# Two graph layers: adjacency-weighted attention, then normalised graph convolution, with pre-layernorm

A Trainium2 kernel in Tile, and a series of changes to it. Each change is traced through the code, then its result is given.

The kernel handles 64 graphs as 32 pairs and keeps each pair's features in `x_tiles[p]`, where both residual additions are made in place. `merge_query_key` and `bias_terms` fold the query and key weights and biases into `m_set`, `gb`, `c_all` and `s0`, and `seven_products` forms each 2-by-2 block matrix product from seven block products in three PSUM tiles. `attend` applies `Exp`, multiplies by the transposed adjacency and divides by a row sum that comes from a ones column in `v`; `convolve` does the second layer. Matmuls and transposes run on the tensor engine, and evacuation and elementwise work is split over the scalar, vector and GpSimd engines. The framework derives the waits from the order in which reads and writes are traced, pool tags with a fixed number of slots reuse the memory, and `tc.issue_after` places some blocks behind a chosen instruction on that instruction's engine.

## The reference

~~~python
import numpy as np
import jax
import jax.numpy as jnp
def _softmax(x, axis=-1):
    return jax.nn.softmax(x, axis=axis)
def _gelu(x):
    return jax.nn.gelu(x, approximate=True)
def _silu(x):
    return jax.nn.silu(x)
def _sigmoid(x):
    return jax.nn.sigmoid(x)
def _layernorm(x, axis=-1, eps=1e-5):
    m = jnp.mean(x, axis=axis, keepdims=True)
    v = jnp.var(x, axis=axis, keepdims=True)
    return (x - m) / jnp.sqrt(v + eps)
def _scatter_add(tgt, idx, src, axis=0):
    return tgt.at[idx].add(src)
def _segment_sum(src, seg, n):
    return jax.ops.segment_sum(src, seg, n)
kernel_name = 'mk_adj_preln_d2_adj_512_bb5bd6'
def setup_inputs(seed: int = 0):
    np.random.seed(seed)
    _w = jnp.asarray
    def _rec_inputs():
        import jax
        import jax.numpy as jnp
        _gk = jax.random.key(seed)
        x = 7.22e-05 + 1 * jax.random.normal(jax.random.fold_in(_gk, 1), (64, 256, 512), jnp.float32)
        _w = (1.0 + jnp.arange(256, dtype=jnp.float32)) ** -0.5
        _w = _w / _w.mean()
        _pij = jnp.clip(0.0625 * _w[:, None] * _w[None, :], 0.0, 1.0)
        _a = jax.random.uniform(jax.random.fold_in(_gk, 2), (64, 256, 256)) < _pij
        _a = jnp.logical_or(_a, jnp.swapaxes(_a, -1, -2))
        _a = jnp.logical_or(_a, jnp.eye(256, dtype=bool))
        _af = _a.astype(jnp.float32)
        _af = _af * jax.random.uniform(jax.random.fold_in(_gk, 3), (64, 256, 256), jnp.float32, 0.05, 1)
        adj = _af
        return x, adj
    x, adj = _rec_inputs()
    def _L0_gnn_setup():
        import jax, jax.numpy as jnp
        import numpy as np
        B, N, D = (8, 2048, 512)
        key = jax.random.key(seed)
        ks = jax.random.split(key, 8)
        scale = 0.5 / np.sqrt(D)
        x = jax.random.normal(ks[0], (B, N, D), dtype=jnp.float32)
        adj = jax.random.uniform(ks[1], (B, N, N), dtype=jnp.float32)
        Wq_w = jax.random.normal(ks[2], (D, D), dtype=jnp.float32) * scale
        Wk_w = jax.random.normal(ks[3], (D, D), dtype=jnp.float32) * scale
        Wv_w = jax.random.normal(ks[4], (D, D), dtype=jnp.float32) * scale
        Wq_b = jnp.zeros((D,), dtype=jnp.float32)
        Wk_b = jnp.zeros((D,), dtype=jnp.float32)
        Wv_b = jnp.zeros((D,), dtype=jnp.float32)
        return {'x': x, 'adj': adj, 'Wq_w': Wq_w, 'Wq_b': Wq_b, 'Wk_w': Wk_w, 'Wk_b': Wk_b, 'Wv_w': Wv_w, 'Wv_b': Wv_b}
    _L0_gnn_all = _L0_gnn_setup()
    _L0_gnn_in = {k: v for k, v in _L0_gnn_all.items() if k in ('Wq_w', 'Wq_b', 'Wk_w', 'Wk_b', 'Wv_w', 'Wv_b', )}
    del _L0_gnn_all
    def _L1_gnn_setup():
        import jax, jax.numpy as jnp
        import numpy as np
        B, N, F_IN, F_OUT = (8, 2048, 512, 512)
        key = jax.random.key(seed)
        k1, k2, k3, k4 = jax.random.split(key, 4)
        X = jax.random.normal(k1, (B, N, F_IN), dtype=jnp.float32)
        A = jax.random.uniform(k2, (B, N, N), dtype=jnp.float32)
        bound = 1.0 / np.sqrt(F_IN)
        W = jax.random.uniform(k3, (F_IN, F_OUT), dtype=jnp.float32, minval=-bound, maxval=bound)
        b = jax.random.uniform(k4, (F_OUT,), dtype=jnp.float32, minval=-bound, maxval=bound)
        return {'X': X, 'A': A, 'W': W, 'b': b}
    _L1_gnn_all = _L1_gnn_setup()
    _L1_gnn_in = {k: v for k, v in _L1_gnn_all.items() if k in ('W', 'b', )}
    del _L1_gnn_all
    return {
        "x": x,
        "adj": adj,
        "L0_gnn_Wq_w": _L0_gnn_in["Wq_w"],
        "L0_gnn_Wq_b": _L0_gnn_in["Wq_b"],
        "L0_gnn_Wk_w": _L0_gnn_in["Wk_w"],
        "L0_gnn_Wk_b": _L0_gnn_in["Wk_b"],
        "L0_gnn_Wv_w": _L0_gnn_in["Wv_w"],
        "L0_gnn_Wv_b": _L0_gnn_in["Wv_b"],
        "L1_gnn_W": _L1_gnn_in["W"],
        "L1_gnn_b": _L1_gnn_in["b"],
    }
def reference(x, adj, L0_gnn_Wq_w, L0_gnn_Wq_b, L0_gnn_Wk_w, L0_gnn_Wk_b, L0_gnn_Wv_w, L0_gnn_Wv_b, L1_gnn_W, L1_gnn_b):
    import jax
    import jax.numpy as jnp
    def _L0_gnn_ref(x, adj, Wq_w, Wq_b, Wk_w, Wk_b, Wv_w, Wv_b):
        import jax, jax.numpy as jnp
        import numpy as np
        B, N, D = (8, 2048, 512)
        query = jnp.einsum('bnd,od->bno', x, Wq_w) + Wq_b
        keyt = jnp.einsum('bnd,od->bno', x, Wk_w) + Wk_b
        value = jnp.einsum('bnd,od->bno', x, Wv_w) + Wv_b
        weight = jnp.einsum('bqd,bkd->bqk', query, keyt)
        weight = adj * jnp.exp(weight)
        weight = weight / jnp.sum(weight, axis=2, keepdims=True)
        return jnp.einsum('bqk,bkd->bqd', weight, value)
    def _L1_gnn_ref(X, A, W, b):
        import jax, jax.numpy as jnp
        import numpy as np
        B, N, F_IN, F_OUT = (8, 2048, 512, 512)
        A_hat = A + jnp.eye(A.shape[-1], dtype=A.dtype)
        d_inv_sqrt = A_hat.sum(axis=-1) ** (-0.5)
        L = A_hat * d_inv_sqrt[:, :, None] * d_inv_sqrt[:, None, :]
        x = X @ W + b
        return jnp.einsum('bij,bjf->bif', L, x)
    h = jnp.maximum(_layernorm(x, axis=-1), 0.0)
    x = x + _L0_gnn_ref(h, adj, L0_gnn_Wq_w, L0_gnn_Wq_b, L0_gnn_Wk_w, L0_gnn_Wk_b, L0_gnn_Wv_w, L0_gnn_Wv_b)
    h = jnp.maximum(_layernorm(x, axis=-1), 0.0)
    x = x + _L1_gnn_ref(h, adj, L1_gnn_W, L1_gnn_b)
    return x
_drawn_inputs = setup_inputs
def setup_inputs(seed=0):
    import zlib
    import numpy as np
    out = dict(_drawn_inputs(seed))
    spreads = {'L0_gnn_Wq_b': (0.0, 0.1), 'L0_gnn_Wk_b': (0.0, 0.1), 'L0_gnn_Wv_b': (0.0, 0.1)}
    factors = {}
    for name, (base, spread) in spreads.items():
        noise = np.random.default_rng([zlib.crc32(name.encode()), seed]).standard_normal(out[name].shape)
        drawn = base * np.exp(spread * noise) if base else spread * noise
        out[name] = jnp.asarray(drawn.astype(out[name].dtype))
    for name, factor in factors.items():
        out[name] = (out[name] * factor).astype(out[name].dtype)
    return out
~~~

## The kernel

This version passes the check below.

~~~python
from contextlib import ExitStack
import concourse.bass as bass
import concourse.tile as tile
from concourse import mybir
from concourse.bass import ts
from concourse.masks import make_identity
from concourse._compat import with_exitstack
F32 = mybir.dt.float32
AF = mybir.ActivationFunctionType
ALU = mybir.AluOpType
AX = mybir.AxisListType
@with_exitstack
def kernel_body(
    ctx: ExitStack,
    tc: tile.TileContext,
    x: bass.AP,
    adj: bass.AP,
    wq: bass.AP,
    bq: bass.AP,
    wk: bass.AP,
    bk: bass.AP,
    wv: bass.AP,
    bv: bass.AP,
    w1: bass.AP,
    b1: bass.AP,
    out: bass.AP,
):
    nc = tc.nc
    P = 128
    B, N, D = x.shape
    G = 2
    NP = B // G
    NB = N // P
    TB = G * NB
    NT = G * N
    DC = D // P
    HD = D // 2
    EPS = 1e-5
    A11, A12, A22, S1, S2, S3, S4 = range(7)
    const = ctx.enter_context(tc.tile_pool(name="const", bufs=1))
    xp = ctx.enter_context(tc.tile_pool(name="xp", bufs=4))
    ap = ctx.enter_context(tc.tile_pool(name="ap", bufs=3))
    p1 = ctx.enter_context(tc.tile_pool(name="p1", bufs=1))
    p2 = ctx.enter_context(tc.tile_pool(name="p2", bufs=2))
    sm = ctx.enter_context(tc.tile_pool(name="sm", bufs=4))
    dr = ctx.enter_context(tc.tile_pool(name="dr", bufs=2, space=bass.MemoryType.DRAM))
    ps_t = ctx.enter_context(tc.tile_pool(name="ps_t", bufs=2, space=bass.MemoryType.PSUM))
    ps_m = ctx.enter_context(tc.tile_pool(name="ps_m", bufs=6, space=bass.MemoryType.PSUM))
    x_tiles, a_tiles = {}, {}
    def load_x(p):
        x_tiles[p] = xp.tile([P, TB, D], F32, tag="x", name=f"x_{p}")
        nc.sync.dma_start(
            x_tiles[p], x[G * p : G * p + G].rearrange("g (nb p) d -> p (g nb) d", p=P)
        )
    def load_a(p):
        a_tiles[p] = ap.tile([P, TB, N], F32, tag="a", name=f"a_{p}")
        nc.sync.dma_start(
            a_tiles[p], adj[G * p : G * p + G].rearrange("g (nb p) k -> p (g nb) k", p=P)
        )
    wk_rows = p1.tile([P, DC, D], F32, tag="gT", name="wk_rows")
    wq_rows = p1.tile([P, DC, D], F32, tag="yS", name="wq_rows")
    wv_rows = p2.tile([P, DC, D], F32, tag="hT", name="wv_rows")
    w1_set = const.tile([P, 7, 2, HD], F32, tag="w1", name="w1_set")
    w1_21 = p1.tile([P, 2, HD], F32, tag="wT", name="w1_21")
    bqT = const.tile([P, DC], F32, tag="bqT", name="bqT")
    bkT = const.tile([P, DC], F32, tag="bkT", name="bkT")
    bv_all = const.tile([P, D], F32, tag="bv", name="bv_all")
    b1_all = const.tile([P, D], F32, tag="b1", name="b1_all")
    nc.gpsimd.dma_start(bqT, bq.rearrange("(c p) -> p c", p=P))
    nc.gpsimd.dma_start(bkT, bk.rearrange("(c p) -> p c", p=P))
    for half in range(2):
        cols = slice(half * HD, (half + 1) * HD)
        nc.sync.dma_start(
            wk_rows[:, :, cols], wk[:, cols].rearrange("(c p) d -> p c d", p=P)
        )
        nc.scalar.dma_start(
            wq_rows[:, :, cols], wq[:, cols].rearrange("(c p) d -> p c d", p=P)
        )
    load_x(0)
    nc.scalar.dma_start(wv_rows, wv.rearrange("(c p) d -> p c d", p=P))
    load_a(0)
    load_x(1)
    load_a(1)
    ident = const.tile([P, P], F32, tag="ident", name="ident")
    make_identity(nc, ident)
    ones_sq = const.tile([P, P], F32, tag="ones_sq", name="ones_sq")
    nc.gpsimd.memset(ones_sq, 1.0)
    minus_half = const.tile([P, TB], F32, tag="mhalf", name="minus_half")
    nc.gpsimd.memset(minus_half, -0.5)
    v = const.tile([P, TB, D + 1], F32, tag="v", name="v")
    nc.gpsimd.memset(v[:, :, HD : HD + 1], 1.0)
    nc.gpsimd.dma_start(bv_all, bv.partition_broadcast(P))
    w1_view = w1.rearrange("(j t p) (i f) -> i j p t f", p=P, t=2, f=HD)
    nc.gpsimd.dma_start(w1_set[:, A11], w1_view[0, 0])
    nc.gpsimd.dma_start(w1_set[:, A12], w1_view[0, 1])
    nc.gpsimd.dma_start(w1_21, w1_view[1, 0])
    nc.gpsimd.dma_start(w1_set[:, A22], w1_view[1, 1])
    nc.gpsimd.dma_start(b1_all, b1.partition_broadcast(P))
    m_set = const.tile([P, 7, 2, HD], F32, tag="m", name="m_set")
    v_set = const.tile([P, 7, 2, HD], F32, tag="wv", name="v_set")
    gb = const.tile([P, DC], F32, tag="gb", name="gb")
    c_all = const.tile([P, D], F32, tag="c", name="c_all")
    s0 = const.tile([P, 1], F32, tag="s0", name="s0")
    sub, add, mult = ALU.subtract, ALU.add, ALU.mult
    def weight_sums(w, w21):
        nc.vector.tensor_tensor(w[:, S1], w21, w[:, A22], add)
        nc.vector.tensor_tensor(w[:, S2], w[:, S1], w[:, A11], sub)
        nc.vector.tensor_tensor(w[:, S3], w[:, A11], w21, sub)
        nc.vector.tensor_tensor(w[:, S4], w[:, A12], w[:, S2], sub)
    def half_of(w, w21, i, j):
        return w21 if (i, j) == (1, 0) else w[:, (A11, A12, None, A22)[2 * i + j]]
    def merge_query_key():
        m21 = p1.tile([P, 2, HD], F32, tag="A1", name="m21")
        for half, dcs in ((0, (0, 1)), (1, (0, 1)), (0, (2, 3)), (1, (2, 3))):
            for dc in dcs:
                pm = ps_m.tile([P, HD], F32, tag="pm", name=f"pm_mT_{dc}_{half}")
                for oc in range(DC):
                    nc.tensor.matmul(
                        pm,
                        wk_rows[:, oc, ts(dc, P)],
                        wq_rows[:, oc, ts(half, HD)],
                        start=oc == 0,
                        stop=oc == DC - 1,
                    )
                copy = nc.scalar.copy if dc < 2 else nc.vector.tensor_copy
                copy(half_of(m_set, m21, half, dc // 2)[:, dc % 2, :], pm)
        weight_sums(m_set, m21)
    def bias_terms():
        pc = ps_m.tile([P, DC + 1], F32, tag="pm", name="pc_gb")
        for dc in range(DC):
            for oc in range(DC):
                nc.tensor.matmul(
                    pc[:, dc : dc + 1],
                    wq_rows[:, oc, ts(dc, P)],
                    bkT[:, oc : oc + 1],
                    start=oc == 0,
                    stop=oc == DC - 1,
                )
        nc.vector.tensor_copy(gb, pc[:, 0:DC])
        bb = const.tile([P, DC], F32, tag="bb", name="bb")
        nc.vector.tensor_tensor(bb, bqT, bkT, mult)
        bs = const.tile([P, 1], F32, tag="bs", name="bs")
        nc.vector.tensor_reduce(bs, bb, AX.X, add)
        pc = ps_m.tile([P, 1], F32, tag="pm", name="pc_s0")
        nc.tensor.matmul(pc, ones_sq, bs, start=True, stop=True)
        nc.vector.tensor_copy(s0, pc)
        bq_sq = p1.tile([P, DC, P], F32, tag="U2", name="bq_sq")
        pc = ps_m.tile([P, D], F32, tag="pm", name="pc_c")
        for oc in range(DC):
            nc.vector.tensor_scalar(bq_sq[:, oc, :], ones_sq, bqT[:, oc : oc + 1], None, mult)
            nc.tensor.matmul(
                pc, bq_sq[:, oc, :], wk_rows[:, oc, :], start=oc == 0, stop=oc == DC - 1
            )
        nc.scalar.copy(c_all, pc)
    def transpose_value_weight():
        v21 = p1.tile([P, 2, HD], F32, tag="U3", name="v21")
        for dc in range(DC):
            pt = ps_t.tile([P, DC, P], F32, tag="pt", name=f"pt_wv_{dc}")
            for oc in range(DC):
                nc.tensor.transpose(pt[:, oc, :], wv_rows[:, oc, ts(dc, P)], ident)
            flat = pt.rearrange("p c o -> p (c o)")
            for half in range(2):
                nc.vector.tensor_copy(
                    half_of(v_set, v21, half, dc // 2)[:, dc % 2, :], flat[:, ts(half, HD)]
                )
        weight_sums(v_set, v21)
    def inverse_root(src, plus, name):
        s = sm.tile([P, TB], F32, tag="ir_s", name=f"irs_{name}")
        nc.gpsimd.tensor_scalar(s, src, plus, None, add)
        r = sm.tile([P, TB], F32, tag="ir_r", name=f"irr_{name}")
        nc.gpsimd.tensor_tensor(r, s, minus_half, ALU.pow)
        return r
    def scale_offset(p, name, scale=None):
        xt = x_tiles[p]
        mv = sm.tile([P, TB, 2], F32, tag="mv", name=f"mv_{name}")
        for t in range(TB):
            st = sm.tile([P, 6], F32, tag="st", name=f"st_{name}_{t}")
            nc.vector.bn_stats(st, xt[:, t, :])
            nc.vector.bn_aggr(mv[:, t, :], st)
        rd = inverse_root(mv[:, :, 1], EPS, name)
        if scale is not None:
            rs = sm.tile([P, TB], F32, tag="rs", name=f"rs_{name}")
            nc.gpsimd.tensor_tensor(rs, rd, scale, mult)
            rd = rs
        nm = sm.tile([P, TB], F32, tag="nm", name=f"nm_{name}")
        nc.gpsimd.tensor_scalar(nm, mv[:, :, 0], -1.0, None, mult)
        nb = sm.tile([P, TB], F32, tag="nb", name=f"nb_{name}")
        nc.gpsimd.tensor_tensor(nb, nm, rd, mult)
        return rd, nb
    def normed(p, name, rd, nb):
        h = p2.tile([P, TB, D], F32, tag="h", name=f"h_{name}")
        for t in range(TB):
            nc.scalar.activation(
                h[:, t, :],
                x_tiles[p][:, t, :],
                AF.Relu,
                bias=nb[:, t : t + 1],
                scale=rd[:, t : t + 1],
            )
        return h
    def key_terms(p, h):
        acc = sm.tile([P, TB], F32, tag="ka", name=f"ka_{p}")
        scratch = p1.tile([P, D], F32, tag="scratch", name=f"hc_{p}")
        for t in range(TB):
            nc.vector.scalar_tensor_tensor(
                scratch, h[:, t, :], 1.0, c_all, mult, mult, accum_out=acc[:, t : t + 1]
            )
        ks = sm.tile([P, TB], F32, tag="ks", name=f"ks_{p}")
        nc.vector.tensor_scalar(ks, acc, s0[:, 0:1], None, add)
        return ks
    def transposed_features(p, h):
        hT = p2.tile([P, DC, NT], F32, tag="hT", name=f"hT_{p}")
        for t in (0, 1, 2, 3) if p == 0 else (2, 3, 0, 1):
            pt = ps_t.tile([P, DC, P], F32, tag="pt", name=f"pt_h_{p}_{t}")
            for dc in range(DC):
                nc.tensor.transpose(pt[:, dc, :], h[:, t, ts(dc, P)], ident)
            nc.scalar.copy(hT[:, :, ts(t, P)], pt)
        b11, b12 = hT[:, 0:2, 0:N], hT[:, 0:2, N:NT]
        b21, b22 = hT[:, 2:4, 0:N], hT[:, 2:4, N:NT]
        hS = p1.tile([P, 4, 2, N], F32, tag="hS", name=f"hS_{p}")
        t1, t2, t3, t4 = (hS[:, i] for i in range(4))
        eng = nc.vector if p == 0 else nc.gpsimd
        eng.tensor_tensor(t1, b12, b11, sub)
        eng.tensor_tensor(t2, b22, t1, sub)
        eng.tensor_tensor(t3, b22, b12, sub)
        eng.tensor_tensor(t4, b21, t2, sub)
        return hT, (b11, b21, b22, t1, t2, t3, t4)
    def seven_products(name, w, parts, weight_moves, first, u2, c11, u3, c22, c21, c12):
        b11, b21, b22, t1, t2, t3, t4 = parts
        banks = {}
        def product(bank, which, part, start):
            if start:
                banks[bank] = ps_m.tile([P, 2, HD], F32, tag="pm", name=f"pm_{name}_{bank}")
            for r in range(2):
                for dt in range(2):
                    left, right = w[:, which, dt, :], part[:, dt, :]
                    if weight_moves:
                        left, right = right, left
                    nc.tensor.matmul(
                        banks[bank][:, r, :],
                        left[:, ts(r, P)],
                        right,
                        start=start and r == 0 and dt == 0,
                        stop=r == 1 and dt == 1,
                        skip_group_check=True,
                    )
            return banks[bank]
        first(product(0, A11, b11, True))
        u2(product(1, S2, t2, True))
        c11(product(0, A12, b21, False))
        u3(product(1, S3, t3, False))
        c22(product(2, S1, t1, True))
        c21(product(1, A22, t4, False))
        return c12(product(2, S4, b22, False))
    def temp(tag, name):
        return p1.tile([P, 2, HD], F32, tag=tag, name=f"{tag}_{name}")
    def key_side(p, parts, then):
        gT = p1.tile([P, DC, NT], F32, tag="gT", name=f"gT_{p}")
        a1, a2, s2, s3 = (temp(tag, f"g{p}") for tag in ("A1", "A2", "U2", "U3"))
        def biased(dst, pm, half):
            for r in range(2):
                last = nc.scalar.activation(
                    dst[:, r, :],
                    pm[:, r, :],
                    AF.Identity,
                    bias=gb[:, 2 * half + r : 2 * half + r + 1],
                )
            return last
        def first(pm):
            biased(a1, pm, 0)
            last = biased(a2, pm, 1)
            with tc.issue_after(last.ins):
                then()
        def block(i, g):
            return gT[:, 2 * i : 2 * i + 2, ts(g, N)]
        last = seven_products(
            f"g_{p}",
            m_set,
            parts,
            False,
            first=first,
            u2=lambda pm: nc.vector.tensor_tensor(s2, pm, a1, add),
            c11=lambda pm: biased(block(0, 0), pm, 0),
            u3=lambda pm: nc.vector.tensor_tensor(s3, pm, a2, add),
            c22=lambda pm: nc.vector.tensor_tensor(block(1, 1), pm, s3, add),
            c21=lambda pm: nc.vector.tensor_tensor(block(1, 0), pm, a2, add),
            c12=lambda pm: nc.vector.tensor_tensor(block(0, 1), pm, s2, add),
        )
        return gT, last.ins
    def values(p, parts, then):
        a1, s2, s3 = (temp(tag, f"v{p}") for tag in ("A1", "U2", "U3"))
        def block(i, g):
            return v[:, 2 * g : 2 * g + 2, i * (HD + 1) : i * (HD + 1) + HD]
        def first(pm):
            last = nc.scalar.copy(a1, pm)
            with tc.issue_after(last.ins):
                then()
        return seven_products(
            f"v_{p}",
            v_set,
            parts,
            True,
            first=first,
            u2=lambda pm: nc.vector.tensor_tensor(s2, pm, a1, add),
            c11=lambda pm: nc.scalar.copy(block(0, 0), pm),
            u3=lambda pm: nc.vector.tensor_tensor(s3, pm, a1, add),
            c22=lambda pm: nc.vector.tensor_tensor(block(1, 1), pm, s3, add),
            c21=lambda pm: nc.vector.tensor_tensor(block(1, 0), pm, a1, add),
            c12=lambda pm: nc.vector.tensor_tensor(block(0, 1), pm, s2, add),
        )
    def transposed_adjacency(p):
        a = a_tiles[p]
        aT = p2.tile([P, TB, N], F32, tag="aT", name=f"aT_{p}")
        for g in range(G):
            pt = ps_t.tile([P, NB, N], F32, tag="pt", name=f"pt_a_{p}_{g}")
            for kb in range(NB):
                for qb in range(NB):
                    nc.tensor.transpose(
                        pt[:, kb, ts(qb, P)], a[:, g * NB + qb, ts(kb, P)], ident
                    )
            nc.scalar.copy(aT[:, g * NB : (g + 1) * NB, :], pt)
        return aT
    def attend(p, hT, gT, ks, aT):
        xt = x_tiles[p]
        wT = p1.tile([P, TB, N], F32, tag="wT", name=f"wT_{p}")
        for g in range(G):
            pm = ps_m.tile([P, NB, N], F32, tag="pm", name=f"pm_s_{p}_{g}")
            for kb in range(NB):
                for oc in range(DC):
                    nc.tensor.matmul(
                        pm[:, kb, :],
                        gT[:, oc, ts(g * NB + kb, P)],
                        hT[:, oc, ts(g, N)],
                        start=oc == 0,
                        stop=oc == DC - 1,
                    )
            rows = slice(g * NB, (g + 1) * NB)
            for kb in range(NB):
                t = g * NB + kb
                nc.scalar.activation(wT[:, t, :], pm[:, kb, :], AF.Exp, bias=ks[:, t : t + 1])
            nc.vector.tensor_tensor(wT[:, rows, :], wT[:, rows, :], aT[:, rows, :], mult)
        for g in range(G):
            for qb in range(NB):
                t = g * NB + qb
                rsum = sm.tile([P, 1], F32, tag="rsum", name=f"rsum_{p}_{t}")
                for half in range(2):
                    width = HD + 1 - half
                    lo = half * (HD + 1)
                    pm = ps_m.tile([P, HD + 1], F32, tag="pm", name=f"pm_o_{p}_{t}_{half}")
                    for kb in range(NB):
                        nc.tensor.matmul(
                            pm[:, 0:width],
                            wT[:, g * NB + kb, ts(qb, P)],
                            v[:, g * NB + kb, lo : lo + width],
                            start=kb == 0,
                            stop=kb == NB - 1,
                        )
                    if half == 0:
                        nc.vector.reciprocal(rsum, pm[:, HD : HD + 1])
                    xh = xt[:, t, ts(half, HD)]
                    last = nc.vector.scalar_tensor_tensor(xh, pm[:, 0:HD], rsum, xh, mult, add)
        return last.ins
    def degrees(p):
        a = a_tiles[p]
        deg = sm.tile([P, TB], F32, tag="deg", name=f"deg_{p}")
        nc.vector.tensor_reduce(deg, a, AX.X, add)
        d = inverse_root(deg, 1.0, f"d{p}")
        flat = dr.tile([NT], F32, tag="drow", name=f"dflat_{p}")
        nc.sync.dma_start(flat.rearrange("(t p) -> p t", p=P), d)
        row = p2.tile([P, NT], F32, tag="drow", name=f"drow_{p}")
        nc.sync.dma_start(row, flat.partition_broadcast(P))
        return d, row
    def weighted_degrees(p, d, row):
        a = a_tiles[p]
        s = sm.tile([P, TB], F32, tag="s", name=f"s_{p}")
        scratch = p1.tile([P, D], F32, tag="scratch", name=f"ad_{p}")
        for t in range(TB):
            nc.vector.scalar_tensor_tensor(
                scratch[:, 0:N],
                a[:, t, :],
                1.0,
                row[:, ts(t // NB, N)],
                mult,
                mult,
                accum_out=s[:, t : t + 1],
            )
        nc.vector.tensor_tensor(s, s, d, add)
        ds = sm.tile([P, TB], F32, tag="ds", name=f"ds_{p}")
        nc.vector.tensor_tensor(ds, s, d, mult)
        return ds
    def convolve(p, h, aT, d, ds):
        xt = x_tiles[p]
        for t in range(TB):
            nc.vector.scalar_tensor_tensor(
                xt[:, t, :], b1_all, ds[:, t : t + 1], xt[:, t, :], mult, add
            )
        yS = p1.tile([P, 7, 2, N], F32, tag="yS", name=f"yS_{p}")
        b11, b21, b22, t1, t2, t3, t4 = parts = [yS[:, i] for i in range(7)]
        def aggregate(fh, g):
            pm = ps_m.tile([P, 2, N], F32, tag="pm", name=f"pm_l_{p}_{g}_{fh}")
            for fi in range(2):
                for jb in range(NB):
                    nc.tensor.matmul(
                        pm[:, fi, :],
                        h[:, g * NB + jb, ts(2 * fh + fi, P)],
                        aT[:, g * NB + jb, :],
                        start=jb == 0,
                        stop=jb == NB - 1,
                    )
            return pm
        nc.scalar.copy(b11, aggregate(0, 0))
        pm12 = aggregate(0, 1)
        nc.vector.tensor_tensor(t1, pm12, b11, sub)
        pm22 = aggregate(1, 1)
        nc.scalar.copy(b22, pm22)
        nc.vector.tensor_tensor(t2, pm22, t1, sub)
        nc.vector.tensor_tensor(t3, b22, pm12, sub)
        pm21 = aggregate(1, 0)
        nc.scalar.copy(b21, pm21)
        nc.vector.tensor_tensor(t4, pm21, t2, sub)
        a1, a2, s2, s3 = (temp(tag, f"w{p}") for tag in ("A1", "A2", "U2", "U3"))
        def block(i, g):
            return xt[:, 2 * g : 2 * g + 2, ts(i, HD)]
        def scaled(dst, pm, g, plus=None):
            for r in range(2):
                dr_ = d[:, 2 * g + r : 2 * g + r + 1]
                if plus is None:
                    nc.scalar.mul(dst[:, r, :], pm[:, r, :], dr_)
                else:
                    nc.vector.scalar_tensor_tensor(
                        dst[:, r, :], pm[:, r, :], dr_, plus[:, r, :], mult, add
                    )
        def into(i, g, pm, more=None):
            if more is not None:
                nc.gpsimd.tensor_tensor(block(i, g), block(i, g), more, add)
            if pm is not None:
                scaled(block(i, g), pm, g, block(i, g))
        def first(pm):
            scaled(a1, pm, 1)
            scaled(a2, pm, 0)
            into(1, 0, None, a2)
        def u2(pm):
            scaled(s2, pm, 1, a1)
            into(0, 1, None, s2)
        def c22(pm):
            into(1, 1, pm)
            into(1, 1, None, s3)
        seven_products(
            f"w_{p}",
            w1_set,
            parts,
            True,
            first=first,
            u2=u2,
            c11=lambda pm: into(0, 0, pm),
            u3=lambda pm: scaled(s3, pm, 1, a1),
            c22=c22,
            c21=lambda pm: into(1, 0, pm),
            c12=lambda pm: into(0, 1, pm),
        )
        rows = out[G * p : G * p + G].rearrange("g (nb p) d -> p (g nb) d", p=P)
        if p == NP - 1:
            for g in range(G):
                nc.sync.dma_start(rows[:, 2 * g : 2 * g + 2, :], xt[:, 2 * g : 2 * g + 2, :])
        else:
            nc.sync.dma_start(rows, xt)
    feats, terms, deg, parts, keys, aTs, ds, second = {}, {}, {}, {}, {}, {}, {}, {}
    norms = {}
    def measure(p):
        norms[p] = scale_offset(p, f"a{p}")
        deg[p] = degrees(p)
    def prepare(p):
        feats[p] = normed(p, f"a{p}", *norms[p])
        if p > 0:
            terms[p] = key_terms(p, feats[p])
    def add_value_bias(p):
        for t in range(TB):
            xh = x_tiles[p][:, t, :]
            (nc.gpsimd if p else nc.vector).tensor_tensor(xh, xh, bv_all, add)
    def turn(p):
        parts[p] = transposed_features(p, feats[p])
        aTs[p] = transposed_adjacency(p)
    def project(p, then_g, then_v):
        keys[p], last = key_side(p, parts[p][1], then_g)
        if p == 0:
            transpose_value_weight()
            with tc.issue_after(last):
                terms[0] = key_terms(0, feats[0])
                add_value_bias(0)
                measure(1)
        last = values(p, parts[p][1], then_v)
        with tc.issue_after(last.ins):
            ds[p] = weighted_degrees(p, *deg[p])
        return last.ins
    def first_layer(p):
        attended = attend(p, parts[p][0], keys[p], terms[p], aTs[p])
        for t in range(TB):
            diag = aTs[p][:, t, ts(t % NB, P)]
            last = nc.gpsimd.tensor_tensor(diag, diag, ident, add)
        if p + 1 < NP:
            with tc.issue_after(last.ins):
                add_value_bias(p + 1)
        norms[p] = scale_offset(p, f"b{p}", deg[p][0])
        if p + 2 < NP:
            with tc.issue_after(attended):
                measure(p + 2)
    def second_layer(p):
        convolve(p, second[p], aTs[p], deg[p][0], ds[p])
    def finish_second_norm(p):
        second[p] = normed(p, f"b{p}", *norms[p])
    merge_query_key()
    measure(0)
    prepare(0)
    turn(0)
    bias_terms()
    def first_rounds():
        prepare(1)
        load_x(2)
        load_a(2)
    last = project(0, lambda: None, first_rounds)
    with tc.issue_after(last):
        weight_sums(w1_set, w1_21)
    turn(1)
    for p in range(NP):
        first_layer(p)
        if p + 1 < NP:
            project(
                p + 1,
                lambda: finish_second_norm(p),
                lambda: prepare(p + 2) if p + 2 < NP else None,
            )
        else:
            finish_second_norm(p)
        if p + 3 < NP:
            load_x(p + 3)
            load_a(p + 3)
        if p == NP - 1:
            second_layer(p - 1)
        if p != NP - 2:
            second_layer(p)
        if p + 2 < NP:
            turn(p + 2)
_INS = [
    "x",
    "adj",
    "L0_gnn_Wq_w",
    "L0_gnn_Wq_b",
    "L0_gnn_Wk_w",
    "L0_gnn_Wk_b",
    "L0_gnn_Wv_w",
    "L0_gnn_Wv_b",
    "L1_gnn_W",
    "L1_gnn_b",
]
_OUTS = [((64, 256, 512), "float32")]
def kernel(**inputs):
    import numpy as _np
    import concourse.bacc as _bacc
    import concourse.tile as _tile
    from concourse import mybir as _mybir
    from concourse.bass_utils import run_bass_kernel_spmd as _run
    nc = _bacc.Bacc("TRN2", target_bir_lowering=False, num_devices=1)
    arrays, args = {}, []
    for name in _INS:
        a = _np.ascontiguousarray(inputs[name])
        arrays[f"in_{name}_dram"] = a
        args.append(nc.dram_tensor(f"in_{name}_dram", a.shape, _mybir.dt.from_np(a.dtype), kind="ExternalInput").ap())
    for i, (shape, dtype) in enumerate(_OUTS):
        dt = _mybir.dt.from_np(_np.dtype(dtype))
        args.append(nc.dram_tensor(f"out_{i}_dram", shape, dt, kind="ExternalOutput").ap())
    with _tile.TileContext(nc) as tc:
        kernel_body(tc, *args)
    r = _run(nc, [arrays], core_ids=[0])
    got = tuple(r.results[0][f"out_{i}_dram"] for i in range(len(_OUTS)))
    return got[0]
~~~

## The check

Each version is built for the chip and then run in the instruction-level simulator with its race detector on. The run must end, and the outputs must be finite and agree with the reference within bounds. A version can fail by a data race (a PSUM bank conflict among them), a semaphore race, a deadlock, NaN or inf, wrong values, a read of memory that it has not written, or a refusal by the build. The simulator fills memory that was never written with NaN and refuses most reads of bytes that still belong to an earlier tile. Tile gives a tile its slot at its first write; tiles of one tag take their slots in the order in which the code first writes them, while other ready work may be reordered; a deadlock over slots is found when the kernel is built.

## Change 1, to the kernel above

~~~diff
--- before.py
+++ after.py
@@ -61,21 +61,15 @@
     wq_rows = p1.tile([P, DC, D], F32, tag="yS", name="wq_rows")
     wv_rows = p2.tile([P, DC, D], F32, tag="hT", name="wv_rows")
     w1_set = const.tile([P, 7, 2, HD], F32, tag="w1", name="w1_set")
-    w1_21 = p1.tile([P, 2, HD], F32, tag="wT", name="w1_21")
+    w1_21 = p1.tile([P, 2, HD], F32, tag="A2", name="w1_21")
     bqT = const.tile([P, DC], F32, tag="bqT", name="bqT")
     bkT = const.tile([P, DC], F32, tag="bkT", name="bkT")
     bv_all = const.tile([P, D], F32, tag="bv", name="bv_all")
     b1_all = const.tile([P, D], F32, tag="b1", name="b1_all")
     nc.gpsimd.dma_start(bqT, bq.rearrange("(c p) -> p c", p=P))
     nc.gpsimd.dma_start(bkT, bk.rearrange("(c p) -> p c", p=P))
-    for half in range(2):
-        cols = slice(half * HD, (half + 1) * HD)
-        nc.sync.dma_start(
-            wk_rows[:, :, cols], wk[:, cols].rearrange("(c p) d -> p c d", p=P)
-        )
-        nc.scalar.dma_start(
-            wq_rows[:, :, cols], wq[:, cols].rearrange("(c p) d -> p c d", p=P)
-        )
+    nc.sync.dma_start(wk_rows, wk.rearrange("(c p) d -> p c d", p=P))
+    nc.scalar.dma_start(wq_rows, wq.rearrange("(c p) d -> p c d", p=P))
     load_x(0)
     nc.scalar.dma_start(wv_rows, wv.rearrange("(c p) d -> p c d", p=P))
     load_a(0)
~~~

The change moves `w1_21` from tag "wT" to tag "A2" in `p1` and loads `wk_rows` and `wq_rows` with one DMA each instead of two column halves. Two things are to be checked: whether every `merge_query_key` matmul waits for the whole-tile loads it reads, and whether `w1_21`'s last read in `weight_sums` can come before `key_side` first writes its own "A2" tile.

`wk_rows` is now written by one `nc.sync.dma_start` and `wq_rows` by one `nc.scalar.dma_start`. The 8 `pm` tiles of `merge_query_key` take 4 matmuls each, and all 32 read a slice of both tiles, so each has a tracked wait on both transfers. The first place holds.

Tag "A2" in `p1` has one slot. `w1_21` takes it, written by the GpSimd-queue load that is traced before `merge_query_key()`. Its last readers are S1 and S3 in `weight_sums(w1_set, w1_21)`, traced under `tc.issue_after(last)`, where `last` is the vector add of `c12` in `values(0)`.

In `key_side(0)`, `biased(a2, pm, 1)` needs that slot. `u3` reads `a2` to form `s3`; `c22` reads `s3` and bank 2; `product(2, S4, b22, False)` writes bank 2 only after that read; then `c12` reads `s2`, the last read of that tile, which holds the single "U2" slot. `values(0)` needs that slot for its own `s2`, which its `c12` reads. So `a2` waits for `weight_sums`, which waits for `values(0)`, which waits for `a2`: a deadlock.

Verdict: it deadlocks.

Result: the version deadlocked.

~~~text
DeadlockException: Deadlock detected!
Tile a_3_774 (needed by I-775, InstDMACopy from kernel.py::57) is waiting for a slot of tag 'a' of pool 'ap' (bufs=3); all of that tag's slots are held by a_0_97, a_1_101, a_2_440.
Tile x_4_1148 (needed by I-1149, InstDMACopy from kernel.py::52) is waiting for a slot of tag 'x' of pool 'xp' (bufs=4); all of that tag's slots are held by x_0_94, x_1_99, x_2_438, x_3_772.
Tile A2_g0_295 (needed by I-305, InstActivation from kernel.py::256) is waiting for a slot of tag 'A2' of pool 'p1' (bufs=1); all of that tag's slots are held by w1_21_85.
Tile pt_wv_2_355 (needed by I-356, InstMatmult from kernel.py::154) is waiting for a slot of tag 'pt' of pool 'ps_t' (bufs=2); all of that tag's slots are held by pt_wv_0_341, pt_wv_1_348.
[cut]
~~~

## Change 2, to the kernel above

~~~diff
--- before.py
+++ after.py
@@ -476,7 +476,7 @@
     def add_value_bias(p):
         for t in range(TB):
             xh = x_tiles[p][:, t, :]
-            (nc.gpsimd if p else nc.vector).tensor_tensor(xh, xh, bv_all, add)
+            nc.gpsimd.tensor_tensor(xh, xh, bv_all, add)
     def turn(p):
         parts[p] = transposed_features(p, feats[p])
         aTs[p] = transposed_adjacency(p)
@@ -485,8 +485,6 @@
         if p == 0:
             transpose_value_weight()
             with tc.issue_after(last):
-                terms[0] = key_terms(0, feats[0])
-                add_value_bias(0)
                 measure(1)
         last = values(p, parts[p][1], then_v)
         with tc.issue_after(last.ins):
@@ -513,6 +511,8 @@
     prepare(0)
     turn(0)
     bias_terms()
+    terms[0] = key_terms(0, feats[0])
+    add_value_bias(0)
     def first_rounds():
         prepare(1)
         load_x(2)
~~~

The change puts every `add_value_bias` on `nc.gpsimd` and moves `key_terms(0, feats[0])` and `add_value_bias(0)` from `project` to just after `bias_terms()`. Two things are to be checked: whether `c_all` and `s0` are written before `key_terms` reads them, and whether `scale_offset` and `normed` have read the unbiased `x_tiles[0]` before the in-place add changes it.

`bias_terms()` ends with `nc.scalar.copy(c_all, pc)` and earlier writes `s0` with `nc.vector.tensor_copy(s0, pc)`. `key_terms(0, feats[0])` is traced on the next line: its four `scalar_tensor_tensor` calls read `c_all`, and its `tensor_scalar` reads `s0[:, 0:1]`. Both writes are traced first, so each read carries a read-after-write dependency. `feats[0]` comes from `prepare(0)`, earlier still. The one "scratch" slot goes to this call before `prepare(1)` or `weighted_degrees(0)` asks for it, and nothing in the call waits on a later tile.

`measure(0)` traces four `bn_stats` reads of `xt[:, t, :]` on the vector engine, and `prepare(0)` traces four `Relu` activations on the scalar engine that read the same slices. `add_value_bias(0)` comes after both, so each of its four GpSimd adds has a write-after-read dependency on one read of each engine. `bv_all` was loaded before that. `attend` reads and writes the same slices later in the trace and is ordered behind the adds.

Verdict: it passes the check.

Result: the version passed the check.

## Change 3, on top of change 2

~~~diff
--- before.py
+++ after.py
@@ -61,7 +61,7 @@
     wq_rows = p1.tile([P, DC, D], F32, tag="yS", name="wq_rows")
     wv_rows = p2.tile([P, DC, D], F32, tag="hT", name="wv_rows")
     w1_set = const.tile([P, 7, 2, HD], F32, tag="w1", name="w1_set")
-    w1_21 = p1.tile([P, 2, HD], F32, tag="wT", name="w1_21")
+    w1_21 = p1.tile([P, 2, HD], F32, tag="A2", name="w1_21")
     bqT = const.tile([P, DC], F32, tag="bqT", name="bqT")
     bkT = const.tile([P, DC], F32, tag="bkT", name="bkT")
     bv_all = const.tile([P, D], F32, tag="bv", name="bv_all")
@@ -286,7 +286,7 @@
             c21=lambda pm: nc.vector.tensor_tensor(block(1, 0), pm, a2, add),
             c12=lambda pm: nc.vector.tensor_tensor(block(0, 1), pm, s2, add),
         )
-        return gT, last.ins
+        return gT
     def values(p, parts, then):
         a1, s2, s3 = (temp(tag, f"v{p}") for tag in ("A1", "U2", "U3"))
         def block(i, g):
@@ -358,8 +358,7 @@
                     if half == 0:
                         nc.vector.reciprocal(rsum, pm[:, HD : HD + 1])
                     xh = xt[:, t, ts(half, HD)]
-                    last = nc.vector.scalar_tensor_tensor(xh, pm[:, 0:HD], rsum, xh, mult, add)
-        return last.ins
+                    nc.vector.scalar_tensor_tensor(xh, pm[:, 0:HD], rsum, xh, mult, add)
     def degrees(p):
         a = a_tiles[p]
         deg = sm.tile([P, TB], F32, tag="deg", name=f"deg_{p}")
@@ -471,8 +470,7 @@
         deg[p] = degrees(p)
     def prepare(p):
         feats[p] = normed(p, f"a{p}", *norms[p])
-        if p > 0:
-            terms[p] = key_terms(p, feats[p])
+        terms[p] = key_terms(p, feats[p])
     def add_value_bias(p):
         for t in range(TB):
             xh = x_tiles[p][:, t, :]
@@ -481,17 +479,15 @@
         parts[p] = transposed_features(p, feats[p])
         aTs[p] = transposed_adjacency(p)
     def project(p, then_g, then_v):
-        keys[p], last = key_side(p, parts[p][1], then_g)
+        keys[p] = key_side(p, parts[p][1], then_g)
         if p == 0:
             transpose_value_weight()
-            with tc.issue_after(last):
-                measure(1)
         last = values(p, parts[p][1], then_v)
         with tc.issue_after(last.ins):
             ds[p] = weighted_degrees(p, *deg[p])
         return last.ins
     def first_layer(p):
-        attended = attend(p, parts[p][0], keys[p], terms[p], aTs[p])
+        attend(p, parts[p][0], keys[p], terms[p], aTs[p])
         for t in range(TB):
             diag = aTs[p][:, t, ts(t % NB, P)]
             last = nc.gpsimd.tensor_tensor(diag, diag, ident, add)
@@ -499,9 +495,6 @@
             with tc.issue_after(last.ins):
                 add_value_bias(p + 1)
         norms[p] = scale_offset(p, f"b{p}", deg[p][0])
-        if p + 2 < NP:
-            with tc.issue_after(attended):
-                measure(p + 2)
     def second_layer(p):
         convolve(p, second[p], aTs[p], deg[p][0], ds[p])
     def finish_second_norm(p):
@@ -511,9 +504,9 @@
     prepare(0)
     turn(0)
     bias_terms()
-    terms[0] = key_terms(0, feats[0])
     add_value_bias(0)
     def first_rounds():
+        measure(1)
         prepare(1)
         load_x(2)
         load_a(2)
@@ -523,6 +516,8 @@
     turn(1)
     for p in range(NP):
         first_layer(p)
+        if p + 2 < NP:
+            measure(p + 2)
         if p + 1 < NP:
             project(
                 p + 1,
~~~

The change gives `w1_21` tag "A2", calls `key_terms` from `prepare` for every pair, and moves the `measure` calls out of their `issue_after` blocks. Two things are to be checked: whether `w1_21` is released by `weight_sums` without waiting on work that needs the "A2" slot, and whether `c_all` and `s0` are written before `prepare(0)` reads them through `key_terms`.

`w1_21` is written by its load first and so takes the one slot of "A2". It is released after S1 and S3 of `weight_sums(w1_set, w1_21)`, traced under `tc.issue_after(last)`; `last` is what `project(0, ...)` returns, the `c12` vector add of `values(0)`. In `key_side(0)`, `biased(a2, pm, 1)` needs the same slot, and `u3` reads `a2` to write `s3`, the first "U3" tile. `v21` shares that single-slot tag and is first written after `s3`.

`transpose_value_weight` copies half 1 of `pt_wv_0` and `pt_wv_1` into `v21`. Those two tiles keep both "pt" slots, so the transposes into `pt_wv_2` cannot start. `v_set`'s S1 reads `v21` and S2 reads S1, so the S2 product of `values(0)` never runs, nor does its `c12`. The circle is closed at `a2`.

`prepare(0)` now traces `key_terms` before `bias_terms()` writes `c_all` and `s0`, so those reads find unwritten memory. That is a second fault. The slots are settled at the build, so the deadlock is met first.

Verdict: it deadlocks.

Result: the version deadlocked.

~~~text
DeadlockException: Deadlock detected!
Tile a_3_776 (needed by I-777, InstDMACopy from kernel.py::57) is waiting for a slot of tag 'a' of pool 'ap' (bufs=3); all of that tag's slots are held by a_0_99, a_1_103, a_2_442.
Tile x_4_1150 (needed by I-1151, InstDMACopy from kernel.py::52) is waiting for a slot of tag 'x' of pool 'xp' (bufs=4); all of that tag's slots are held by x_0_96, x_1_101, x_2_440, x_3_774.
Tile A2_g0_309 (needed by I-319, InstActivation from kernel.py::262) is waiting for a slot of tag 'A2' of pool 'p1' (bufs=1); all of that tag's slots are held by w1_21_85.
Tile pt_wv_2_369 (needed by I-370, InstMatmult from kernel.py::160) is waiting for a slot of tag 'pt' of pool 'ps_t' (bufs=2); all of that tag's slots are held by pt_wv_0_355, pt_wv_1_362.
[cut]
~~~

## Change 4, on top of change 2

~~~diff
--- before.py
+++ after.py
@@ -122,8 +122,7 @@
                         start=oc == 0,
                         stop=oc == DC - 1,
                     )
-                copy = nc.scalar.copy if dc < 2 else nc.vector.tensor_copy
-                copy(half_of(m_set, m21, half, dc // 2)[:, dc % 2, :], pm)
+                nc.scalar.copy(half_of(m_set, m21, half, dc // 2)[:, dc % 2, :], pm)
         weight_sums(m_set, m21)
     def bias_terms():
         pc = ps_m.tile([P, DC + 1], F32, tag="pm", name="pc_gb")
~~~

The change makes `merge_query_key` evacuate every `pm` tile with `nc.scalar.copy`, where `nc.vector.tensor_copy` had handled `dc` of 2 and 3. Two things are to be checked: whether `weight_sums` on the vector engine waits for all scalar writes to `m_set` and `m21`, and whether the "pm" slots of `ps_m` are freed without a cycle through the scalar queue.

Eight `nc.scalar.copy` calls now fill the merged weight: two each into A11, A12 and A22 of `m_set` and two into `m21`, as `half_of` selects. `weight_sums(m_set, m21)` is traced after all eight. S1 reads `m21` and A22, S2 reads S1 and A11, S3 reads A11 and `m21`, and S4 reads A12 and S2. Every operand written by the scalar engine therefore reaches the vector engine through a read-after-write dependency, and a wait is emitted for it. The copy's function and fp32 dtype are the same on either engine.

Each `pm` is `[P, HD]` in fp32, 1 KiB per partition, padded to one 2 KiB bank; the PSUM page of the Trainium skill gives 8 banks, and `ps_m` has 6 of them. For its data, copy j waits for the four matmuls of tile j. Tiles 7 and 8 wait for copies 1 and 2. The scalar engine's loads of `wq_rows` and `wv_rows` take fresh slots, and `normed` needs no `pm`. Every such wait points to the same tile or a lower-numbered one, so no circle forms.

Verdict: it passes the check.

Result: the version passed the check.
